# A change to a kernel

A Trainium2 kernel in raw Bass. Each change is traced through the code before it is run; then its result is given, and at the end why.

## The inputs

From the reference program:

~~~python
kernel_name = 'mk_conv_preact_d1_conv_nchw512_a931c7'
_drawn_inputs = setup_inputs
def setup_inputs(seed: int = 0):
    np.random.seed(seed)
    _w = jnp.asarray
    def _rec_inputs():
        import jax
        import jax.numpy as jnp
        _gk = jax.random.key(seed)
        x = -7.109e-05 + 0.9999 * jax.random.normal(jax.random.fold_in(_gk, 1), (8, 512, 128, 128), jnp.float32)
        return x
    x = _rec_inputs()
    def _L0_conv_setup():
        import jax, jax.numpy as jnp
        import numpy as np
        GROUPS = 32
        C = 512
        CG = C // GROUPS
        B, H, W = (8, 128, 128)
        EPS = 1e-05
        def _gn(x, w, b):
            m = jnp.mean(x, axis=(2, 3), keepdims=True)
            v = jnp.mean((x - m) ** 2, axis=(2, 3), keepdims=True)
            xn = (x - m) * jax.lax.rsqrt(v + EPS)
            return xn * w[None, :, None, None] + b[None, :, None, None]
        def _conv1x1(x, w, b):
            return jnp.einsum('nchw,oc->nohw', x, w) + b[None, :, None, None]
        key = jax.random.key(seed)
        ks = jax.random.split(key, 12)
        s = lambda k, shape: jax.random.normal(k, shape, dtype=jnp.float32) * 0.05
        return {'x': jax.random.normal(ks[0], (B, C, H, W), dtype=jnp.float32), 'w_cc': s(ks[1], (CG, 2 * CG)), 'b_cc': s(ks[2], (CG,)), 'gn1_w': jnp.ones((CG,), jnp.float32), 'gn1_b': jnp.zeros((CG,), jnp.float32), 'w_s1': s(ks[3], (CG, CG)), 'b_s1': s(ks[4], (CG,)), 'w_ph': s(ks[5], (CG, CG)), 'b_ph': s(ks[6], (CG,)), 'w_pw': s(ks[7], (CG, CG)), 'b_pw': s(ks[8], (CG,)), 'w_s3': s(ks[9], (CG, CG, 3, 3)), 'b_s3': s(ks[10], (CG,)), 'gn2_w': jnp.ones((CG,), jnp.float32), 'gn2_b': jnp.zeros((CG,), jnp.float32)}
    _L0_conv_all = _L0_conv_setup()
    _L0_conv_in = {k: v for k, v in _L0_conv_all.items() if k in ('w_cc', 'b_cc', 'gn1_w', 'gn1_b', 'w_s1', 'b_s1', 'w_ph', 'b_ph', 'w_pw', 'b_pw', 'w_s3', 'b_s3', 'gn2_w', 'gn2_b', )}
    del _L0_conv_all
    return {
        "x": x,
        "L0_conv_w_cc": _L0_conv_in["w_cc"],
        "L0_conv_b_cc": _L0_conv_in["b_cc"],
        "L0_conv_gn1_w": _L0_conv_in["gn1_w"],
        "L0_conv_gn1_b": _L0_conv_in["gn1_b"],
        "L0_conv_w_s1": _L0_conv_in["w_s1"],
        "L0_conv_b_s1": _L0_conv_in["b_s1"],
        "L0_conv_w_ph": _L0_conv_in["w_ph"],
        "L0_conv_b_ph": _L0_conv_in["b_ph"],
        "L0_conv_w_pw": _L0_conv_in["w_pw"],
        "L0_conv_b_pw": _L0_conv_in["b_pw"],
        "L0_conv_w_s3": _L0_conv_in["w_s3"],
        "L0_conv_b_s3": _L0_conv_in["b_s3"],
        "L0_conv_gn2_w": _L0_conv_in["gn2_w"],
        "L0_conv_gn2_b": _L0_conv_in["gn2_b"],
    }
def setup_inputs(seed=0):
    import zlib
    import numpy as np
    out = dict(_drawn_inputs(seed))
    spreads = {'L0_conv_gn1_w': (1.0, 0.2),
     'L0_conv_gn1_b': (0.0, 0.8),
     'L0_conv_gn2_w': (1.0, 0.6),
     'L0_conv_gn2_b': (0.0, 0.8)}
    factors = {'L0_conv_w_s1': 22.983,
     'L0_conv_b_s1': 8.0,
     'L0_conv_w_ph': 8.0,
     'L0_conv_b_ph': 8.0,
     'L0_conv_w_pw': 8.0,
     'L0_conv_b_pw': 8.0,
     'L0_conv_b_s3': 64.0}
    for name, (base, spread) in spreads.items():
        noise = np.random.default_rng([zlib.crc32(name.encode()), seed]).standard_normal(out[name].shape)
        drawn = base * np.exp(spread * noise) if base else spread * noise
        out[name] = jnp.asarray(drawn.astype(out[name].dtype))
    for name, factor in factors.items():
        out[name] = (out[name] * factor).astype(out[name].dtype)
    return out
~~~

## The kernel

This version passes the check below.

~~~python
from contextlib import ExitStack
import concourse.bass as bass
from concourse import mybir
F32 = mybir.dt.float32
BF16 = mybir.dt.bfloat16
ALU = mybir.AluOpType
ACT = mybir.ActivationFunctionType
AX_X = mybir.AxisListType.X
P = 128
N, C, HT, W = 8, 512, 128, 128
CG = 16
RB = P // CG
NB = HT // RB
GROUPS = N * C // CG
PIX = HT * W
WP = W + 2
UNITS = GROUPS // 2
XS = 4
EPS = 1e-5
KW = 3
HALO = 2 * CG * KW
HALF = 2
BB = 4
RUN = (NB - 2) * WP + W
ACT_BANDS = 14
W_LOADS = 6
PER = 4
def conv_attention(nc, x, by_channel, wconv, same_channel, row_masks, halo_mask, out):
    x_g = x.rearrange("n (g c) (b r) w -> (n g) r c b w", c=CG, r=RB)
    out_g = out.rearrange("n (g c) (b r) w -> (n g) r c b w", c=CG, r=RB)
    with ExitStack() as ctx:
        def sb(name, shape, dt=F32):
            return ctx.enter_context(nc.sbuf_tensor(name, shape, dt))
        def psum(name, shape):
            return ctx.enter_context(nc.psum_tensor(name, shape, F32))
        def sem(name):
            return ctx.enter_context(nc.semaphore(name))
        xt = sb("xt", [P, XS, 2, NB, W])
        gated = sb("gated", [P, 2, 2, NB, WP])
        halo = sb("halo", [HALO, 2, 2, NB * WP])
        sp_buf = sb("sp_buf", [P, 4, NB, W])
        junk = sb("junk", [P, 3, NB * W], BF16)
        weights = sb("weights", [P, by_channel.shape[1]])
        whalo_in = sb("whalo_in", [HALO, CG])
        masks = sb("masks", [P, 3, RB])
        hmask = sb("hmask", [HALO, RB])
        W_conv = sb("W_conv", [P, KW, P])
        w_part = sb("w_part", [P, 2, KW, P])
        W_halo = sb("W_halo", [HALO, P])
        W_s1h = sb("W_s1h", [P, P])
        W_s1w = sb("W_s1w", [P, P])
        W_rows = sb("W_rows", [P, P])
        W_cols = sb("W_cols", [P, P])
        b_pos = sb("b_pos", [P, 2])
        W_ph = sb("W_ph", [P, P])
        W_pw = sb("W_pw", [P, P])
        W_gap = sb("W_gap", [P, P])
        W_gmp = sb("W_gmp", [P, P])
        M_all = sb("M_all", [P, P])
        M_chan = sb("M_chan", [P, P])
        S_chan = sb("S_chan", [P, P])
        sums = sb("sums", [P, 2, 2, NB + W])
        sums_n = sb("sums_n", [P, 2, 2, NB + W])
        tot = sb("tot", [P, 2, 2])
        mx = sb("mx", [P, 2, 2])
        mx_x = sb("mx_x", [P, 2, 2, RB])
        gmx = sb("gmx", [P, 2, 2])
        gap_n = sb("gap_n", [P, 2, 2])
        gmx_n = sb("gmx_n", [P, 2, 2])
        gap_s = sb("gap_s", [P, 2, 2])
        negm = sb("negm", [P, 4, 2])
        ssq = sb("ssq", [P, 2, 2])
        var_e = sb("var_e", [P, 2, 2])
        rstd = sb("rstd", [P, 4, 2])
        gate_h = sb("gate_h", [P, 2, 2, NB])
        gate_hr = sb("gate_hr", [P, 2, 2, NB])
        gate_w = sb("gate_w", [P, 2, 2, W])
        ch = sb("ch", [P, 10, 2])
        cgate = sb("cgate", [P, 2, 2])
        kfac = sb("kfac", [P, 4, 2])
        consts = sb("consts", [P, 8])
        ssum2 = sb("ssum2", [P, 4, 2])
        share2 = sb("share2", [P, 4, 2])
        negm2 = sb("negm2", [P, 4])
        ssq2 = sb("ssq2", [P, 4])
        var2_e = sb("var2_e", [P, 4])
        rstd2 = sb("rstd2", [P, 4])
        scale2 = sb("scale2", [P, 4])
        sh2 = sb("sh2", [P, 4])
        bias2 = sb("bias2", [P, 4])
        conv_ps = psum("conv_ps", [P, 2, HALF * BB, W])
        norm_ps = psum("norm_ps", [P, 512])
        pos_ps = psum("pos_ps", [P, 512])
        gn2_ps = psum("gn2_ps", [P, 512])
        cw_ps = psum("cw_ps", [P, 512])
        w_in = sem("w_in")
        w_dve = sem("w_dve")
        w_pe = sem("w_pe")
        w_pool = sem("w_pool")
        x_in = [[sem(f"x_in{s}{j}") for j in range(2)] for s in range(XS)]
        halo_in = [[sem(f"halo_in{s}{j}") for j in range(2)] for s in range(2)]
        stored = [sem(f"stored{s}") for s in range(4)]
        sums_done = sem("sums_done")
        tot_done = sem("tot_done")
        mx_done = sem("mx_done")
        mxx_done = sem("mxx_done")
        mean_mm = sem("mean_mm")
        negm_done = sem("negm_done")
        sq_done = sem("sq_done")
        var_mm = sem("var_mm")
        var_done = sem("var_done")
        rstd_done = sem("rstd_done")
        sn_done = sem("sn_done")
        pos_mm = sem("pos_mm")
        gates_done = sem("gates_done")
        ghr_done = sem("ghr_done")
        gp_act = sem("gp_act")
        gp_dve = sem("gp_dve")
        mod_done = sem("mod_done")
        conv_mm = sem("conv_mm")
        evac = sem("evac")
        mean2_mm = sem("mean2_mm")
        negm2_done = sem("negm2_done")
        sq2_done = sem("sq2_done")
        var2_mm = sem("var2_mm")
        var2_done = sem("var2_done")
        aff2 = sem("aff2")
        sig2 = sem("sig2")
        fin_a = sem("fin_a")
        final = sem("final")
        mxs_mm = sem("mxs_mm")
        gmx_done = sem("gmx_done")
        cin = sem("cin")
        ch_mm = sem("ch_mm")
        ch_done = sem("ch_done")
        cgn = sem("cgn")
        cgate_done = sem("cgate_done")
        kfac_done = sem("kfac_done")
        def later(n, first):
            return not isinstance(n, int) or n >= first
        def real(u):
            return not isinstance(u, int) or 0 <= u < UNITS
        def turns(eng, body):
            first, last = 1, (UNITS - 4) // PER
            for t in range(-3, first * PER):
                body(t, t % PER)
            with eng.Fori(first, last) as turn:
                for q in range(PER):
                    body(turn * PER + q, q)
            for t in range(last * PER, UNITS + 1):
                body(t, t % PER)
        ends = [0]
        for k in (2 * CG, KW * 3 * CG, CG, CG, CG, len(_VECS)):
            ends.append(ends[-1] + k)
        wcc_rep, wconv_rep, ws1_rep, wph_rep, wpw_rep, vec = [
            weights[:, i:e] for i, e in zip(ends[:-1], ends[1:])]
        wcc_rep = wcc_rep.rearrange("p (s o) -> p s o", s=2)
        wconv_rep = wconv_rep.rearrange("p (kw kh o) -> p kw kh o", kw=KW, kh=3)
        V = {n: vec[:, i:i + 1] for i, n in enumerate(_VECS)}
        block = ctx.enter_context(nc.Block())
        @block.sync
        def _(sp):
            sp.dma_start(weights[:].rearrange("p k -> p () k"), by_channel.rearrange("c k -> c () k").to_broadcast(
                [CG, RB, by_channel.shape[1]])).then_inc(w_in, 16)
            hv = wconv.rearrange("c (kw kh o) -> (c kw) kh o", kw=KW, kh=3)
            sp.dma_start(whalo_in[0:HALO // 2, :], hv[:, 0, :]).then_inc(w_in, 16)
            sp.dma_start(whalo_in[HALO // 2:HALO, :], hv[:, 2, :]).then_inc(w_in, 16)
            sp.dma_start(S_chan[:, :], same_channel).then_inc(w_in, 16)
            sp.dma_start(masks[:], row_masks).then_inc(w_in, 16)
            sp.dma_start(hmask[:, :], halo_mask).then_inc(w_in, 16)
            def body(t, q):
                u, s = t - 1, (q - 1) % XS
                v, vs = t + 3, (q + 3) % XS
                h, hs = t + 1, (q + 1) % 2
                def group(rows, n):
                    size = CG * PIX
                    at = n * size if isinstance(n, int) else sp.snap(n * size)
                    first = rows[0, 0]
                    return [bass.AP(tensor=first.tensor, offset=at + r * W, ap=[list(d) for d in first.ap])
                            for r in range(RB)]
                def load(j):
                    if real(v):
                        come = group(x_g, 2 * v + j)
                        if later(v, XS):
                            sp.wait_ge(final, 2 * (v - XS) + j + 1)
                        for r in range(RB):
                            sp.dma_start(xt[r:P:RB, vs, j], come[r]).then_inc(x_in[vs][j], 16)
                def store(j):
                    if real(u):
                        g = 2 * (s % 2) + j
                        to = group(out_g, 2 * u + j)
                        sp.wait_ge(final, 2 * u + j + 1)
                        for r in range(RB):
                            sp.dma_start(to[r], sp_buf[r:P:RB, g]).then_inc(stored[g], 16)
                def halo_rows(j):
                    if real(h):
                        flat = gated[:, hs, j].rearrange("p b w -> p (b w)")
                        sp.wait_ge(mod_done, 2 * h + j + 1)
                        for side in range(2):
                            row = RB - 1 if side == 0 else 0
                            src = flat[row:P:RB, 0:NB * WP]
                            at = 0 if side == 0 else WP
                            shifts = bass.AP(tensor=src.tensor, offset=src.offset + at,
                                             ap=[list(src.ap[0]), [1, KW], [1, RUN]])
                            to = WP if side == 0 else 0
                            sp.dma_start(halo[side * CG * KW:(side + 1) * CG * KW, hs, j, to:to + RUN],
                                         shifts).then_inc(halo_in[hs][j], 16)
                load(0)
                store(0)
                halo_rows(0)
                halo_rows(1)
                load(1)
                store(1)
            turns(sp, body)
            for g in range(4):
                sp.wait_ge(stored[g], 16 * RB * (GROUPS // 4))
        @block.gpsimd
        def _(pool):
            nc.gpsimd.memset(M_all[:, :], 1.0 / (CG * PIX)).then_inc(w_pool, 1)
            for i, value in enumerate((-0.5, 1.0 / (NB * W), 1.0, EPS)):
                nc.gpsimd.memset(consts[:, 2 * i:2 * i + 2], value).then_inc(w_pool, 1)
            nc.gpsimd.memset(halo[:], 0.0).then_inc(w_pool, 1)
            pool.wait_ge(w_pool, 6)
            pool.wait_ge(w_in, 16 * W_LOADS)
            def affine2(u, s, j):
                g = 2 * (s % 2) + j
                n = 2 * u + j
                pool.wait_ge(var2_done, n + 1)
                if later(n, 4):
                    pool.wait_ge(sig2, n - 3)
                nc.gpsimd.tensor_tensor(rstd2[:, g:g + 1], var2_e[:, g:g + 1], consts[:, 0:1],
                                        ALU.pow).then_inc(aff2, 1)
                pool.wait_ge(aff2, 4 * n + 1)
                nc.gpsimd.tensor_tensor(scale2[:, g:g + 1], rstd2[:, g:g + 1], V["gn2_w"],
                                        ALU.mult).then_inc(aff2, 1)
                pool.wait_ge(aff2, 4 * n + 2)
                nc.gpsimd.tensor_tensor(sh2[:, g:g + 1], scale2[:, g:g + 1], negm2[:, g:g + 1],
                                        ALU.mult).then_inc(aff2, 1)
                pool.wait_ge(aff2, 4 * n + 3)
                nc.gpsimd.tensor_tensor(bias2[:, g:g + 1], sh2[:, g:g + 1], V["gn2_b"],
                                        ALU.add).then_inc(aff2, 1)
            def channel_in(u, s):
                d = s % 2
                pool.wait_ge(tot_done, u + 1)
                if later(u, 2):
                    pool.wait_ge(ch_mm, u - 1)
                nc.gpsimd.tensor_tensor(gap_s[:, d], tot[:, d], consts[:, 2:4], ALU.mult).then_inc(cin, 1)
                pool.wait_ge(cin, 3 * u + 1)
                pool.wait_ge(negm_done, u + 1)
                nc.gpsimd.tensor_tensor(gap_n[:, d], gap_s[:, d], negm[:, s], ALU.add).then_inc(cin, 1)
                pool.wait_ge(gmx_done, u + 1)
                nc.gpsimd.tensor_tensor(gmx_n[:, d], gmx[:, d], negm[:, s], ALU.add).then_inc(cin, 1)
            def channel_norm(u, s):
                pool.wait_ge(ch_done, u + 1)
                if later(u, 1):
                    pool.wait_ge(cgate_done, u)
                nc.gpsimd.tensor_tensor(ch[:, 1], ch[:, 0], V["b_cc"].to_broadcast([P, 2]), ALU.add).then_inc(cgn, 1)
                pool.wait_ge(cgn, 9 * u + 1)
                nc.gpsimd.tensor_tensor(ch[:, 2], ch[:, 1], consts[:, 4:6], ALU.mult).then_inc(cgn, 1)
                pool.wait_ge(cgn, 9 * u + 2)
                nc.gpsimd.tensor_tensor(ch[:, 3], ch[:, 1], ch[:, 2], ALU.subtract).then_inc(cgn, 1)
                pool.wait_ge(cgn, 9 * u + 3)
                nc.gpsimd.tensor_tensor(ch[:, 4], ch[:, 3], ch[:, 3], ALU.mult).then_inc(cgn, 1)
                pool.wait_ge(cgn, 9 * u + 4)
                nc.gpsimd.tensor_tensor(ch[:, 5], ch[:, 4], consts[:, 6:8], ALU.add).then_inc(cgn, 1)
                pool.wait_ge(cgn, 9 * u + 5)
                nc.gpsimd.tensor_tensor(ch[:, 6], ch[:, 5], consts[:, 0:2], ALU.pow).then_inc(cgn, 1)
                pool.wait_ge(cgn, 9 * u + 6)
                nc.gpsimd.tensor_tensor(ch[:, 7], ch[:, 3], ch[:, 6], ALU.mult).then_inc(cgn, 1)
                pool.wait_ge(cgn, 9 * u + 7)
                nc.gpsimd.tensor_tensor(ch[:, 8], ch[:, 7], V["gn1_w"].to_broadcast([P, 2]), ALU.mult).then_inc(cgn, 1)
                pool.wait_ge(cgn, 9 * u + 8)
                nc.gpsimd.tensor_tensor(ch[:, 9], ch[:, 8], V["gn1_b"].to_broadcast([P, 2]), ALU.add).then_inc(cgn, 1)
            def body(t, q):
                a, sa = t + 1, (q + 1) % XS
                b, sb_ = t - 1, (q - 1) % XS
                if real(a):
                    pool.wait_ge(var_done, a + 1)
                    if later(a, 4):
                        pool.wait_ge(final, 2 * (a - XS) + 2)
                    nc.gpsimd.tensor_tensor(rstd[:, sa], var_e[:, sa % 2], consts[:, 0:2],
                                            ALU.pow).then_inc(rstd_done, 1)
                if real(b):
                    affine2(b, sb_, 1)
                if real(a):
                    channel_in(a, sa)
                    channel_norm(a, sa)
                if real(t):
                    affine2(t, q, 0)
                if real(a):
                    pool.wait_ge(cgate_done, a + 1)
                    pool.wait_ge(rstd_done, a + 1)
                    nc.gpsimd.tensor_tensor(kfac[:, sa], cgate[:, sa % 2], rstd[:, sa],
                                            ALU.mult).then_inc(kfac_done, 1)
            turns(pool, body)
        @block.scalar
        def _(act):
            act.wait_ge(w_in, 16 * W_LOADS)
            act.wait_ge(w_pool, 6)
            def evacuate(u, s, h):
                j, k = h // 2, h % 2
                g = 2 * (s % 2) + j
                act.wait_ge(conv_mm, 4 * u + h + 1)
                if k == 0:
                    if later(u, 2):
                        act.wait_ge(stored[g], 8 * RB * (u - s % 2))
                nc.scalar.activation(sp_buf[:, g, k * 8:k * 8 + 8], conv_ps[:, h % 2], ACT.Identity,
                                     bias=V["b_s3"], accum_out=ssum2[:, g, k:k + 1]).then_inc(evac, 1)
            def square2(u, s, j):
                g = 2 * (s % 2) + j
                n = 2 * u + j
                act.wait_ge(mean2_mm, n + 1)
                if later(n, 4):
                    act.wait_ge(aff2, 4 * (n - 4) + 4)
                nc.scalar.activation(share2[:, g], gn2_ps[:, 0:2], ACT.Copy, scale=-1.0,
                                     accum_out=negm2[:, g:g + 1]).then_inc(negm2_done, 1)
                act.wait_ge(negm2_done, n + 1)
                act.wait_ge(evac, 2 * n + 2)
                if later(n, 1):
                    act.wait_ge(sq2_done, n)
                nc.scalar.activation(junk[:, 2], sp_buf[:, g].rearrange("p b w -> p (b w)"), ACT.Square,
                                     bias=negm2[:, g:g + 1], accum_out=ssq2[:, g:g + 1]).then_inc(sq2_done, 1)
            def variance2(u, s, j):
                g = 2 * (s % 2) + j
                n = 2 * u + j
                act.wait_ge(var2_mm, n + 1)
                if later(n, 4):
                    act.wait_ge(aff2, 4 * (n - 4) + 1)
                nc.scalar.activation(var2_e[:, g:g + 1], gn2_ps[:, 2:3], ACT.Identity,
                                     bias=consts[:, 6:7]).then_inc(var2_done, 1)
            def spatial_gate(u, s, j):
                g = 2 * (s % 2) + j
                n = 2 * u + j
                act.wait_ge(aff2, 4 * n + 4)
                act.wait_ge(sq2_done, n + 1)
                flat = sp_buf[:, g].rearrange("p b w -> p (b w)")
                nc.scalar.activation(flat, flat, ACT.Sigmoid, scale=scale2[:, g:g + 1],
                                     bias=bias2[:, g:g + 1]).then_inc(sig2, 1)
            def body(t, q):
                a, sa = t + 1, (q + 1) % XS
                da = sa % 2
                b, sb_ = t - 1, (q - 1) % XS
                if real(b):
                    evacuate(b, sb_, 3)
                if real(a):
                    act.wait_ge(mean_mm, a + 1)
                    if later(a, 4):
                        act.wait_ge(final, 2 * (a - XS) + 2)
                    nc.scalar.activation(negm[:, sa], norm_ps[:, 0:2], ACT.Copy, scale=-1.0).then_inc(negm_done, 1)
                    act.wait_ge(negm_done, a + 1)
                    for j in range(2):
                        act.wait_ge(x_in[sa][j], 4 * RB * (a - sa) + 16 * RB)
                        if later(a, 1):
                            act.wait_ge(sq_done, 2 * a + j - 1)
                        nc.scalar.activation(junk[:, j], xt[:, sa, j].rearrange("p b w -> p (b w)"), ACT.Square,
                                             bias=negm[:, sa, j:j + 1],
                                             accum_out=ssq[:, da, j:j + 1]).then_inc(sq_done, 1)
                if real(b):
                    square2(b, sb_, 1)
                if real(t):
                    evacuate(t, q, 0)
                if real(a):
                    pos = pos_ps[:, 0:2 * (NB + W)].rearrange("p (j n) -> p j n", j=2)
                    act.wait_ge(pos_mm, a + 1)
                    act.wait_ge(rstd_done, a + 1)
                    for j in range(2):
                        nc.scalar.activation(gate_h[:, da, j], pos[:, j, 0:NB], ACT.Sigmoid,
                                             scale=rstd[:, sa, j:j + 1], bias=b_pos[:, 0:1]).then_inc(gates_done, 1)
                    if later(a, 2):
                        act.wait_ge(gp_dve, 2 * (a - 1))
                    for j in range(2):
                        nc.scalar.activation(gate_w[:, da, j], pos[:, j, NB:NB + W], ACT.Sigmoid,
                                             scale=rstd[:, sa, j:j + 1], bias=b_pos[:, 1:2]).then_inc(gates_done, 1)
                def gate_products(j):
                    if real(a):
                        act.wait_ge(ghr_done, a + 1)
                        act.wait_ge(gates_done, 4 * a + 4)
                        if later(a, 2):
                            act.wait_ge(conv_mm, 4 * (a - 2) + 4)
                        for i in range(ACT_BANDS):
                            ins = nc.scalar.activation(gated[:, da, j, i, 1:1 + W], gate_w[:, da, j], ACT.Copy,
                                                       scale=gate_hr[:, da, j, i:i + 1])
                        ins.then_inc(gp_act, 1)
                if real(b):
                    variance2(b, sb_, 1)
                gate_products(0)
                if real(t):
                    evacuate(t, q, 1)
                gate_products(1)
                if real(b):
                    spatial_gate(b, sb_, 1)
                if real(t):
                    square2(t, q, 0)
                if real(a):
                    act.wait_ge(cgn, 9 * a + 9)
                    if later(a, 2):
                        act.wait_ge(kfac_done, a - 1)
                    nc.scalar.activation(cgate[:, da], ch[:, 9], ACT.Sigmoid).then_inc(cgate_done, 1)
                if real(t):
                    evacuate(t, q, 2)
                    variance2(t, q, 0)
                    spatial_gate(t, q, 0)
            turns(act, body)
        @block.vector
        def _(dve):
            made = [0]
            def link(ins):
                made[0] += 1
                ins.then_inc(w_dve, 1)
                dve.wait_ge(w_dve, made[0])
            dve.wait_ge(w_in, 16 * W_LOADS)
            def expand(dst, rep, mask, parts=P):
                link(nc.vector.tensor_tensor(dst.rearrange("p (o r) -> p o r", r=RB),
                                             rep.unsqueeze(2).to_broadcast([parts, CG, RB]),
                                             mask.unsqueeze(1).to_broadcast([parts, CG, RB]), ALU.mult))
            for kw in range(KW):
                expand(W_conv[:, kw], wconv_rep[:, kw, 1], masks[:, 1])
                for i, kh in enumerate((0, 2)):
                    expand(w_part[:, i, kw], wconv_rep[:, kw, kh], masks[:, kh])
                    link(nc.vector.tensor_tensor(W_conv[:, kw], W_conv[:, kw], w_part[:, i, kw], ALU.add))
            expand(W_halo[:, :], whalo_in[:, :], hmask[:, :], HALO)
            expand(W_s1h[:, :], ws1_rep[:, :], masks[:, 1])
            expand(W_ph[:, :], wph_rep[:, :], masks[:, 1])
            expand(W_pw[:, :], wpw_rep[:, :], masks[:, 1])
            expand(W_gmp[:, :], wcc_rep[:, 1], masks[:, 1])
            for dst, rep in ((W_s1w, ws1_rep[:, :]), (W_gap, wcc_rep[:, 0])):
                link(nc.vector.tensor_scalar(dst[:, :].rearrange("p (o r) -> p o r", r=RB),
                                             rep.unsqueeze(2).to_broadcast([P, CG, RB]), 1.0 / RB, None, ALU.mult))
            link(nc.vector.tensor_scalar(M_chan[:, :], S_chan[:, :], 1.0 / PIX, None, ALU.mult))
            dve.wait_ge(w_pe, 1)
            link(nc.vector.tensor_copy(W_rows[:, :], pos_ps[:, 0:P]))
            link(nc.vector.tensor_copy(W_cols[:, :], pos_ps[:, P:2 * P]))
            link(nc.vector.tensor_tensor(b_pos[:, :], pos_ps[:, 2 * P:2 * P + 2], vec[:, 4:6], ALU.add))
            for s in range(2):
                for col in (0, WP - 1):
                    link(nc.vector.memset(gated[:, s, :, :, col:col + 1], 0.0))
            def finish(u, s, j):
                g = 2 * (s % 2) + j
                n = 2 * u + j
                flat = sp_buf[:, g].rearrange("p b w -> p (b w)")
                xf = xt[:, s, j].rearrange("p b w -> p (b w)")
                dve.wait_ge(sig2, n + 1)
                nc.vector.scalar_tensor_tensor(flat, xf, negm[:, s, j:j + 1], flat, ALU.add, ALU.mult).then_inc(fin_a, 1)
                dve.wait_ge(fin_a, n + 1)
                dve.wait_ge(kfac_done, u + 1)
                nc.vector.scalar_tensor_tensor(flat, flat, kfac[:, s, j:j + 1], xf, ALU.mult, ALU.add).then_inc(final, 1)
            def body(t, q):
                a, sa = t + 1, (q + 1) % XS
                da = sa % 2
                b, sb_ = t - 1, (q - 1) % XS
                c, sc = t + 2, (q + 2) % XS
                dc = sc % 2
                if real(b):
                    finish(b, sb_, 0)
                if real(a):
                    dve.wait_ge(negm_done, a + 1)
                    if later(a, 2):
                        dve.wait_ge(pos_mm, a - 1)
                    for j in range(2):
                        nc.vector.tensor_scalar(sums_n[:, da, j, 0:NB], sums[:, da, j, 0:NB], 1.0 / W,
                                                negm[:, sa, j:j + 1], ALU.mult, ALU.add)
                        ins = nc.vector.tensor_scalar(sums_n[:, da, j, NB:], sums[:, da, j, NB:], 1.0 / NB,
                                                      negm[:, sa, j:j + 1], ALU.mult, ALU.add)
                    ins.then_inc(sn_done, 1)
                def row_sums(j):
                    if real(c):
                        if later(c, 2):
                            dve.wait_ge(sn_done, c - 1)
                        dve.wait_ge(x_in[sc][j], 4 * RB * (c - sc) + 16 * RB)
                        nc.vector.tensor_reduce(sums[:, dc, j, 0:NB], xt[:, sc, j], AX_X,
                                                ALU.add).then_inc(sums_done, 1)
                def column_sums(j):
                    if real(c):
                        nc.vector.tensor_reduce(sums[:, dc, j, NB:], xt[:, sc, j].rearrange("p b w -> p w b"), AX_X,
                                                ALU.add).then_inc(sums_done, 1)
                def modulate(j):
                    if real(a):
                        dve.wait_ge(gp_act, 2 * a + j + 1)
                        dve.wait_ge(gp_dve, 2 * a + j + 1)
                        nc.vector.scalar_tensor_tensor(gated[:, da, j, :, 1:1 + W], xt[:, sa, j],
                                                       negm[:, sa, j:j + 1], gated[:, da, j, :, 1:1 + W],
                                                       ALU.add, ALU.mult).then_inc(mod_done, 1)
                row_sums(0)
                if real(a):
                    dve.wait_ge(mxs_mm, a + 1)
                    if later(a, 2):
                        dve.wait_ge(cin, 3 * (a - 1))
                    nc.vector.tensor_reduce(gmx[:, da], cw_ps[:, 0:2 * RB].rearrange("p (j r) -> p j r", j=2),
                                            AX_X, ALU.max).then_inc(gmx_done, 1)
                    dve.wait_ge(var_mm, a + 1)
                    if later(a, 2):
                        dve.wait_ge(rstd_done, a - 1)
                    nc.vector.tensor_scalar(var_e[:, da], norm_ps[:, 2:4], EPS, None, ALU.add).then_inc(var_done, 1)
                row_sums(1)
                if real(c):
                    dve.wait_ge(sums_done, 4 * c + 2)
                    if later(c, 2):
                        dve.wait_ge(cin, 3 * (c - 2) + 1)
                    nc.vector.tensor_reduce(tot[:, dc], sums[:, dc, :, 0:NB], AX_X, ALU.add).then_inc(tot_done, 1)
                if real(a):
                    dve.wait_ge(gates_done, 4 * a + 4)
                    dve.wait_ge(rstd_done, a + 1)
                    if later(a, 2):
                        dve.wait_ge(gp_act, 2 * (a - 1))
                    nc.vector.tensor_tensor(gate_hr[:, da], gate_h[:, da],
                                            rstd[:, sa].unsqueeze(2).to_broadcast([P, 2, NB]),
                                            ALU.mult).then_inc(ghr_done, 1)
                    dve.wait_ge(ghr_done, a + 1)
                    if later(a, 2):
                        dve.wait_ge(conv_mm, 4 * (a - 2) + 4)
                    for j in range(2):
                        nb = NB - ACT_BANDS
                        nc.vector.tensor_tensor(gated[:, da, j, ACT_BANDS:, 1:1 + W],
                                                gate_w[:, da, j].unsqueeze(1).to_broadcast([P, nb, W]),
                                                gate_hr[:, da, j, ACT_BANDS:].unsqueeze(2).to_broadcast([P, nb, W]),
                                                ALU.mult).then_inc(gp_dve, 1)
                column_sums(0)
                column_sums(1)
                if real(a):
                    dve.wait_ge(ch_mm, a + 1)
                    if later(a, 1):
                        dve.wait_ge(cgn, 9 * (a - 1) + 1)
                    nc.vector.tensor_tensor(ch[:, 0], cw_ps[:, 16:18], rstd[:, sa], ALU.mult).then_inc(ch_done, 1)
                if real(c):
                    if later(c, 1):
                        dve.wait_ge(mxx_done, c)
                    nc.vector.tensor_reduce(mx[:, dc], xt[:, sc].rearrange("p j b w -> p j (b w)"), AX_X,
                                            ALU.max).then_inc(mx_done, 1)
                    dve.wait_ge(mx_done, c + 1)
                    if later(c, 2):
                        dve.wait_ge(mxs_mm, c - 1)
                    nc.vector.tensor_tensor(mx_x[:, dc], mx[:, dc].unsqueeze(2).to_broadcast([P, 2, RB]),
                                            masks[:, 1].unsqueeze(1).to_broadcast([P, 2, RB]),
                                            ALU.mult).then_inc(mxx_done, 1)
                modulate(0)
                modulate(1)
                if real(b):
                    finish(b, sb_, 1)
            turns(dve, body)
        @block.tensor
        def _(pe):
            pe.wait_ge(w_dve, 23)
            nc.tensor.matmul(pos_ps[:, 0:P], W_s1h[:, :], W_ph[:, :], start=True, stop=True)
            nc.tensor.matmul(pos_ps[:, P:2 * P], W_s1w[:, :], W_pw[:, :], start=True, stop=True)
            nc.tensor.matmul(pos_ps[:, 2 * P:2 * P + 1], W_ph[:, :], V["b_s1"], start=True, stop=True)
            nc.tensor.matmul(pos_ps[:, 2 * P + 1:2 * P + 2], W_pw[:, :], V["b_s1"], start=True,
                             stop=True).then_inc(w_pe, 1)
            pe.wait_ge(w_dve, 26)
            pe.wait_ge(w_pool, 6)
            pos = pos_ps[:, 0:2 * (NB + W)].rearrange("p (j n) -> p j n", j=2)
            def mm(ps, lhsT, rhs, start=True, stop=True):
                return nc.tensor.matmul(ps, lhsT, rhs, start=start, stop=stop)
            def body(t, q):
                a, sa = t + 1, (q + 1) % XS
                da = sa % 2
                b, sb_ = t - 1, (q - 1) % XS
                def mean():
                    if real(a):
                        pe.wait_ge(tot_done, a + 1)
                        if later(a, 1):
                            pe.wait_ge(var_done, a)
                        mm(norm_ps[:, 0:2], M_all[:, :], tot[:, da]).then_inc(mean_mm, 1)
                def maxima():
                    if real(a):
                        pe.wait_ge(mxx_done, a + 1)
                        if later(a, 1):
                            pe.wait_ge(ch_done, a)
                        mm(cw_ps[:, 0:2 * RB], S_chan[:, :], mx_x[:, da].rearrange("p j r -> p (j r)")).then_inc(mxs_mm, 1)
                def mean2(u, s, j):
                    if real(u):
                        g = 2 * (s % 2) + j
                        n = 2 * u + j
                        pe.wait_ge(evac, 2 * n + 2)
                        if later(n, 1):
                            pe.wait_ge(var2_done, n)
                        mm(gn2_ps[:, 0:2], M_chan[:, :], ssum2[:, g]).then_inc(mean2_mm, 1)
                def var2(u, s, j):
                    if real(u):
                        g = 2 * (s % 2) + j
                        n = 2 * u + j
                        pe.wait_ge(sq2_done, n + 1)
                        pe.wait_ge(negm2_done, n + 1)
                        mm(gn2_ps[:, 2:3], M_chan[:, :], ssq2[:, g:g + 1]).then_inc(var2_mm, 1)
                def variance():
                    if real(a):
                        pe.wait_ge(sq_done, 2 * a + 2)
                        pe.wait_ge(negm_done, a + 1)
                        mm(norm_ps[:, 2:4], M_all[:, :], ssq[:, da]).then_inc(var_mm, 1)
                def positions():
                    if real(a):
                        pe.wait_ge(sn_done, a + 1)
                        if later(a, 1):
                            pe.wait_ge(gates_done, 4 * a)
                        mm(pos[:, :, 0:NB], W_rows[:, :], sums_n[:, da, :, 0:NB])
                        mm(pos[:, :, NB:NB + W], W_cols[:, :], sums_n[:, da, :, NB:]).then_inc(pos_mm, 1)
                def channel():
                    if real(a):
                        pe.wait_ge(cin, 3 * a + 3)
                        pe.wait_ge(gmx_done, a + 1)
                        mm(cw_ps[:, 16:18], W_gap[:, :], gap_n[:, da], stop=False)
                        mm(cw_ps[:, 16:18], W_gmp[:, :], gmx_n[:, da], start=False).then_inc(ch_mm, 1)
                def conv(h, first, last):
                    if not real(t):
                        return
                    j, k = h // 2, h % 2
                    d = q % 2
                    if first == 0:
                        pe.wait_ge(mod_done, 2 * t + j + 1)
                        if later(4 * t + h, 2):
                            pe.wait_ge(evac, 4 * t + h - 1)
                    for i in range(first, last):
                        w, bank = i // 2, i % 2
                        band = (2 * k + bank) * BB
                        o = conv_ps[:, h % 2, bank * BB:(bank + 1) * BB]
                        if w < KW:
                            mm(o, W_conv[:, w], gated[:, d, j, band:band + BB, w:w + W],
                               start=w == 0, stop=False)
                        else:
                            if bank == 0:
                                pe.wait_ge(halo_in[d][j], 16 * (t - d) + 32)
                            rows = halo[:, d, j].rearrange("p (b w) -> p b w", w=WP)
                            ins = mm(o, W_halo[:, :], rows[:, band:band + BB, 0:W], start=False)
                    if last == 8:
                        ins.then_inc(conv_mm, 1)
                mean()
                conv(0, 0, 2)
                mean2(b, sb_, 1)
                conv(0, 2, 4)
                maxima()
                conv(0, 4, 7)
                variance()
                conv(0, 7, 8)
                positions()
                conv(1, 0, 1)
                var2(b, sb_, 1)
                conv(1, 1, 7)
                channel()
                conv(1, 7, 8)
                conv(2, 0, 3)
                mean2(t, q, 0)
                conv(2, 3, 8)
                conv(3, 0, 4)
                var2(t, q, 0)
                conv(3, 4, 8)
            turns(pe, body)
_VECS = ["b_cc", "gn1_w", "gn1_b", "b_s1", "b_ph", "b_pw", "b_s3", "gn2_w", "gn2_b"]
def kernel(**inputs):
    import numpy as np
    import concourse.bacc as bacc
    from concourse.bass_utils import run_bass_kernel_spmd
    def get(name):
        return np.asarray(inputs["L0_conv_" + name])
    r = np.arange(P) % RB
    o = np.arange(RB)
    same_channel = (np.arange(P)[:, None] // RB == np.arange(P)[None, :] // RB).astype(np.float32)
    row_masks = np.stack([o[None, :] == (r[:, None] + 1 - kh) for kh in range(3)], 1).astype(np.float32)
    halo_mask = np.zeros((HALO, RB), np.float32)
    halo_mask[:HALO // 2, 0] = 1
    halo_mask[HALO // 2:, RB - 1] = 1
    wconv = get("w_s3").transpose(1, 3, 2, 0).reshape(CG, KW * 3 * CG)
    arrays = {
        "x": np.asarray(inputs["x"]),
        "by_channel": np.concatenate([get("w_cc").reshape(CG, 2, CG).transpose(2, 1, 0).reshape(CG, 2 * CG),
                                      wconv, get("w_s1"), get("w_ph").T, get("w_pw").T,
                                      np.stack([get(n) for n in _VECS], 1)], 1),
        "wconv": wconv,
        "same_channel": same_channel,
        "row_masks": row_masks.reshape(P, 3 * RB),
        "halo_mask": halo_mask,
    }
    arrays = {f"in_{n}": np.ascontiguousarray(a) for n, a in arrays.items()}
    nc = bacc.Bacc("TRN2", target_bir_lowering=False, num_devices=1)
    t = {n[3:]: nc.dram_tensor(n, a.shape, mybir.dt.from_np(a.dtype), kind="ExternalInput").ap()
         for n, a in arrays.items()}
    out = nc.dram_tensor("out_0", (N, C, HT, W), F32, kind="ExternalOutput").ap()
    conv_attention(nc, t["x"], t["by_channel"], t["wconv"],
                   t["same_channel"], t["row_masks"], t["halo_mask"], out)
    res = run_bass_kernel_spmd(nc, [arrays], core_ids=[0])
    return res.results[0]["out_0"]
~~~

## The check

Each version is built for the chip and then run in the instruction-level simulator with its race detector on. The run must end, and the outputs must be finite and agree with the reference within bounds. A version can fail by a data race, a semaphore race, a deadlock, NaN or inf, wrong values, a read of memory that it has not written, or a refusal by the build. The simulator fills memory that was never written with NaN and refuses most reads of bytes that still belong to an earlier tile.

## Change 1, to the kernel above

~~~diff
--- before.py
+++ after.py
@@ -44,6 +44,7 @@
         whalo_in = sb("whalo_in", [HALO, CG])
         masks = sb("masks", [P, 3, RB])
         hmask = sb("hmask", [HALO, RB])
+        mask_pix = sb("mask_pix", [P, RB])
         W_conv = sb("W_conv", [P, KW, P])
         w_part = sb("w_part", [P, 2, KW, P])
         W_halo = sb("W_halo", [HALO, P])
@@ -63,7 +64,7 @@
         sums_n = sb("sums_n", [P, 2, 2, NB + W])
         tot = sb("tot", [P, 2, 2])
         mx = sb("mx", [P, 2, 2])
-        mx_x = sb("mx_x", [P, 2, 2, RB])
+        spread_in = sb("spread_in", [P, 2, 2 + 2 * RB])
         gmx = sb("gmx", [P, 2, 2])
         gap_n = sb("gap_n", [P, 2, 2])
         gmx_n = sb("gmx_n", [P, 2, 2])
@@ -79,7 +80,7 @@
         cgate = sb("cgate", [P, 2, 2])
         kfac = sb("kfac", [P, 4, 2])
         consts = sb("consts", [P, 8])
-        ssum2 = sb("ssum2", [P, 4, 2])
+        ssum2_first = sb("ssum2_first", [P, 2, 2])
         share2 = sb("share2", [P, 4, 2])
         negm2 = sb("negm2", [P, 4])
         ssq2 = sb("ssq2", [P, 4])
@@ -120,6 +121,7 @@
         conv_mm = sem("conv_mm")
         evac = sem("evac")
         mean2_mm = sem("mean2_mm")
+        spread_mm = sem("spread_mm")
         negm2_done = sem("negm2_done")
         sq2_done = sem("sq2_done")
         var2_mm = sem("var2_mm")
@@ -128,7 +130,6 @@
         sig2 = sem("sig2")
         fin_a = sem("fin_a")
         final = sem("final")
-        mxs_mm = sem("mxs_mm")
         gmx_done = sem("gmx_done")
         cin = sem("cin")
         ch_mm = sem("ch_mm")
@@ -140,6 +141,8 @@
             return not isinstance(n, int) or n >= first
         def real(u):
             return not isinstance(u, int) or 0 <= u < UNITS
+        def ssum2(s, j):
+            return ssum2_first[:, s % 2] if j == 0 else spread_in[:, s % 2, 0:2]
         def turns(eng, body):
             first, last = 1, (UNITS - 4) // PER
             for t in range(-3, first * PER):
@@ -157,6 +160,8 @@
         wcc_rep = wcc_rep.rearrange("p (s o) -> p s o", s=2)
         wconv_rep = wconv_rep.rearrange("p (kw kh o) -> p kw kh o", kw=KW, kh=3)
         V = {n: vec[:, i:i + 1] for i, n in enumerate(_VECS)}
+        MAXIMA = slice(2, 2 + 2 * RB)
+        VAR2 = slice(2 + 2 * RB, 3 + 2 * RB)
         block = ctx.enter_context(nc.Block())
         @block.sync
         def _(sp):
@@ -305,11 +310,14 @@
                     if later(u, 2):
                         act.wait_ge(stored[g], 8 * RB * (u - s % 2))
                 nc.scalar.activation(sp_buf[:, g, k * 8:k * 8 + 8], conv_ps[:, h % 2], ACT.Identity,
-                                     bias=V["b_s3"], accum_out=ssum2[:, g, k:k + 1]).then_inc(evac, 1)
+                                     bias=V["b_s3"], accum_out=ssum2(s, j)[:, k:k + 1]).then_inc(evac, 1)
             def square2(u, s, j):
                 g = 2 * (s % 2) + j
                 n = 2 * u + j
-                act.wait_ge(mean2_mm, n + 1)
+                if j == 0:
+                    act.wait_ge(mean2_mm, u + 1)
+                else:
+                    act.wait_ge(spread_mm, u + 3)
                 if later(n, 4):
                     act.wait_ge(aff2, 4 * (n - 4) + 4)
                 nc.scalar.activation(share2[:, g], gn2_ps[:, 0:2], ACT.Copy, scale=-1.0,
@@ -326,7 +334,7 @@
                 act.wait_ge(var2_mm, n + 1)
                 if later(n, 4):
                     act.wait_ge(aff2, 4 * (n - 4) + 1)
-                nc.scalar.activation(var2_e[:, g:g + 1], gn2_ps[:, 2:3], ACT.Identity,
+                nc.scalar.activation(var2_e[:, g:g + 1], gn2_ps[:, VAR2], ACT.Identity,
                                      bias=consts[:, 6:7]).then_inc(var2_done, 1)
             def spatial_gate(u, s, j):
                 g = 2 * (s % 2) + j
@@ -427,6 +435,7 @@
                 link(nc.vector.tensor_scalar(dst[:, :].rearrange("p (o r) -> p o r", r=RB),
                                              rep.unsqueeze(2).to_broadcast([P, CG, RB]), 1.0 / RB, None, ALU.mult))
             link(nc.vector.tensor_scalar(M_chan[:, :], S_chan[:, :], 1.0 / PIX, None, ALU.mult))
+            link(nc.vector.tensor_scalar(mask_pix[:, :], masks[:, 1], float(PIX), None, ALU.mult))
             dve.wait_ge(w_pe, 1)
             link(nc.vector.tensor_copy(W_rows[:, :], pos_ps[:, 0:P]))
             link(nc.vector.tensor_copy(W_cols[:, :], pos_ps[:, P:2 * P]))
@@ -453,6 +462,11 @@
                 if real(b):
                     finish(b, sb_, 0)
                 if real(a):
+                    dve.wait_ge(spread_mm, a + 1)
+                    if later(a, 2):
+                        dve.wait_ge(cin, 3 * (a - 1))
+                    nc.vector.tensor_reduce(gmx[:, da], gn2_ps[:, MAXIMA].rearrange("p (j r) -> p j r", j=2),
+                                            AX_X, ALU.max).then_inc(gmx_done, 1)
                     dve.wait_ge(negm_done, a + 1)
                     if later(a, 2):
                         dve.wait_ge(pos_mm, a - 1)
@@ -482,11 +496,6 @@
                                                        ALU.add, ALU.mult).then_inc(mod_done, 1)
                 row_sums(0)
                 if real(a):
-                    dve.wait_ge(mxs_mm, a + 1)
-                    if later(a, 2):
-                        dve.wait_ge(cin, 3 * (a - 1))
-                    nc.vector.tensor_reduce(gmx[:, da], cw_ps[:, 0:2 * RB].rearrange("p (j r) -> p j r", j=2),
-                                            AX_X, ALU.max).then_inc(gmx_done, 1)
                     dve.wait_ge(var_mm, a + 1)
                     if later(a, 2):
                         dve.wait_ge(rstd_done, a - 1)
@@ -520,7 +529,7 @@
                     dve.wait_ge(ch_mm, a + 1)
                     if later(a, 1):
                         dve.wait_ge(cgn, 9 * (a - 1) + 1)
-                    nc.vector.tensor_tensor(ch[:, 0], cw_ps[:, 16:18], rstd[:, sa], ALU.mult).then_inc(ch_done, 1)
+                    nc.vector.tensor_tensor(ch[:, 0], cw_ps[:, 0:2], rstd[:, sa], ALU.mult).then_inc(ch_done, 1)
                 if real(c):
                     if later(c, 1):
                         dve.wait_ge(mxx_done, c)
@@ -528,9 +537,9 @@
                                             ALU.max).then_inc(mx_done, 1)
                     dve.wait_ge(mx_done, c + 1)
                     if later(c, 2):
-                        dve.wait_ge(mxs_mm, c - 1)
-                    nc.vector.tensor_tensor(mx_x[:, dc], mx[:, dc].unsqueeze(2).to_broadcast([P, 2, RB]),
-                                            masks[:, 1].unsqueeze(1).to_broadcast([P, 2, RB]),
+                        dve.wait_ge(spread_mm, c - 1)
+                    nc.vector.tensor_tensor(spread_in[:, dc, 2:].rearrange("p (j r) -> p j r", j=2), mx[:, dc].unsqueeze(2).to_broadcast([P, 2, RB]),
+                                            mask_pix[:, :].unsqueeze(1).to_broadcast([P, 2, RB]),
                                             ALU.mult).then_inc(mxx_done, 1)
                 modulate(0)
                 modulate(1)
@@ -539,13 +548,13 @@
             turns(dve, body)
         @block.tensor
         def _(pe):
-            pe.wait_ge(w_dve, 23)
+            pe.wait_ge(w_dve, 24)
             nc.tensor.matmul(pos_ps[:, 0:P], W_s1h[:, :], W_ph[:, :], start=True, stop=True)
             nc.tensor.matmul(pos_ps[:, P:2 * P], W_s1w[:, :], W_pw[:, :], start=True, stop=True)
             nc.tensor.matmul(pos_ps[:, 2 * P:2 * P + 1], W_ph[:, :], V["b_s1"], start=True, stop=True)
             nc.tensor.matmul(pos_ps[:, 2 * P + 1:2 * P + 2], W_pw[:, :], V["b_s1"], start=True,
                              stop=True).then_inc(w_pe, 1)
-            pe.wait_ge(w_dve, 26)
+            pe.wait_ge(w_dve, 27)
             pe.wait_ge(w_pool, 6)
             pos = pos_ps[:, 0:2 * (NB + W)].rearrange("p (j n) -> p j n", j=2)
             def mm(ps, lhsT, rhs, start=True, stop=True):
@@ -560,27 +569,35 @@
                         if later(a, 1):
                             pe.wait_ge(var_done, a)
                         mm(norm_ps[:, 0:2], M_all[:, :], tot[:, da]).then_inc(mean_mm, 1)
-                def maxima():
-                    if real(a):
-                        pe.wait_ge(mxx_done, a + 1)
-                        if later(a, 1):
-                            pe.wait_ge(ch_done, a)
-                        mm(cw_ps[:, 0:2 * RB], S_chan[:, :], mx_x[:, da].rearrange("p j r -> p (j r)")).then_inc(mxs_mm, 1)
-                def mean2(u, s, j):
-                    if real(u):
-                        g = 2 * (s % 2) + j
-                        n = 2 * u + j
-                        pe.wait_ge(evac, 2 * n + 2)
-                        if later(n, 1):
-                            pe.wait_ge(var2_done, n)
-                        mm(gn2_ps[:, 0:2], M_chan[:, :], ssum2[:, g]).then_inc(mean2_mm, 1)
+                def spread():
+                    if real(b) or real(a):
+                        lo = 0 if real(b) else 2
+                        hi = 2 + 2 * RB if real(a) else 2
+                        if real(b):
+                            pe.wait_ge(evac, 4 * b + 4)
+                            pe.wait_ge(var2_done, 2 * b + 1)
+                        if real(a):
+                            pe.wait_ge(mxx_done, a + 1)
+                            if later(a, 1):
+                                pe.wait_ge(gmx_done, a)
+                        mm(gn2_ps[:, lo:hi], M_chan[:, :], spread_in[:, da, lo:hi]).then_inc(spread_mm, 1)
+                def mean2_first():
+                    if real(t):
+                        pe.wait_ge(evac, 4 * t + 2)
+                        if not real(b):
+                            pe.wait_ge(gmx_done, a + 1)
+                        else:
+                            pe.wait_ge(var2_done, 2 * t)
+                        mm(gn2_ps[:, 0:2], M_chan[:, :], ssum2_first[:, q % 2]).then_inc(mean2_mm, 1)
                 def var2(u, s, j):
                     if real(u):
                         g = 2 * (s % 2) + j
                         n = 2 * u + j
                         pe.wait_ge(sq2_done, n + 1)
                         pe.wait_ge(negm2_done, n + 1)
-                        mm(gn2_ps[:, 2:3], M_chan[:, :], ssq2[:, g:g + 1]).then_inc(var2_mm, 1)
+                        if j == 1 and real(a):
+                            pe.wait_ge(gmx_done, a + 1)
+                        mm(gn2_ps[:, VAR2], M_chan[:, :], ssq2[:, g:g + 1]).then_inc(var2_mm, 1)
                 def variance():
                     if real(a):
                         pe.wait_ge(sq_done, 2 * a + 2)
@@ -596,9 +613,10 @@
                 def channel():
                     if real(a):
                         pe.wait_ge(cin, 3 * a + 3)
-                        pe.wait_ge(gmx_done, a + 1)
-                        mm(cw_ps[:, 16:18], W_gap[:, :], gap_n[:, da], stop=False)
-                        mm(cw_ps[:, 16:18], W_gmp[:, :], gmx_n[:, da], start=False).then_inc(ch_mm, 1)
+                        if later(a, 1):
+                            pe.wait_ge(ch_done, a)
+                        mm(cw_ps[:, 0:2], W_gap[:, :], gap_n[:, da], stop=False)
+                        mm(cw_ps[:, 0:2], W_gmp[:, :], gmx_n[:, da], start=False).then_inc(ch_mm, 1)
                 def conv(h, first, last):
                     if not real(t):
                         return
@@ -624,10 +642,8 @@
                         ins.then_inc(conv_mm, 1)
                 mean()
                 conv(0, 0, 2)
-                mean2(b, sb_, 1)
-                conv(0, 2, 4)
-                maxima()
-                conv(0, 4, 7)
+                spread()
+                conv(0, 2, 7)
                 variance()
                 conv(0, 7, 8)
                 positions()
@@ -637,7 +653,7 @@
                 channel()
                 conv(1, 7, 8)
                 conv(2, 0, 3)
-                mean2(t, q, 0)
+                mean2_first()
                 conv(2, 3, 8)
                 conv(3, 0, 4)
                 var2(t, q, 0)
~~~

### Trace

1. The hunks, in order:
   - `mask_pix` [P, RB] is new in SBUF.
   - `mx_x` gives way to `spread_in` [P, 2, 18].
   - `ssum2` [P,4,2] gives way to `ssum2_first` [P,2,2] and a helper `ssum2(s, j)`.
   - Semaphore `spread_mm` replaces `mxs_mm`.
   - Slices `MAXIMA` (2:18) and `VAR2` (18:19) of `gn2_ps` are named.
   - ACT: `accum_out` moves, `square2` waits on `mean2_mm` or `spread_mm`, `variance2` reads column 18.
   - DVE: one more `link`; `gmx` moves to just after `finish(b, sb_, 0)` and reads `gn2_ps`; `ch[:, 0]` reads `cw_ps[:, 0:2]`; the maxima go to `spread_in`.
   - PE: constants 24 and 27; `spread()` merges `maxima` and the second `mean2`; `mean2_first`, `var2` and `channel` get other waits.

2. Setup counts. The `kw` loop makes 3 × 5 = 15 links, then `W_halo` 16, four expands to 20, two 1/RB scalings to 22, `M_chan` 23, `mask_pix` 24. The wait of 24 covers everything the first matmuls read, and the three links after `w_pe` end at 27. `mask_pix` is linked before the body reads it. The counts agree.

3. Values. `M_chan` is `S_chan / PIX` and `mask_pix` is `masks[:, 1] * PIX` with PIX = 16384, a power of two. Each column of `spread_in[..., 2:]` has one nonzero row per channel, so the product returns the plain maximum. The shape is 2 + 16 = 18 columns, in one bank, and `VAR2` is column 18, outside it.

4. `spread_mm` counts. The first call with work is t = -1 (a = 0): count 1. At t = 0 it is 2; at t = 1 (a = 2, b = 0) it is 3. After iteration t the count is t + 2 = a + 1 = b + 3. DVE waits for a + 1, ACT for `u + 3`. At t = 127 only b is real and the count is 129 = 126 + 3; at t = 128 it is 130 = 127 + 3. `mean2_mm` is now raised once per unit, t + 1, matching `u + 1`. These close.

5. Which half of `spread_in`? PE reads `spread_in[:, da]` with da the parity of t + 1, equal to that of b = t - 1. ACT fills columns 0:2 with `s % 2` of unit b, DVE fills 2:18 with `dc` of the same unit a. `evac` at 4b + 4 and `mxx_done` at a + 1 cover both writers. With b unreal, `lo = 2`, so no unwritten column is read.

6. Reuse of these buffers. `evacuate(t, q, 2)` overwrites the columns of unit t - 2, read by `spread` of iteration t - 1; ACT already passed `act.wait_ge(spread_mm, u + 3)` for that unit. `ssum2_first` is guarded likewise by the `mean2_mm` wait of unit t - 2. DVE's write for c waits `spread_mm` at c - 1, the spread of a = c - 2. No overwrite comes early.

7. Deadlock? At t, `spread` needs `evac` 4t (ACT's first step of t, fed by PE's previous trip), `var2_done` 2b + 1 (ACT's previous trip), `mxx_done` a + 1 (DVE's previous trip) and `gmx_done` a (DVE's previous trip). DVE's `gmx` comes after `finish(b, sb_, 0)`, which needs `sig2` from ACT's previous trip. `var2(b, sb_, 1)` needs `gmx_done` a + 1, early in DVE's trip. Every edge points backwards or to an earlier place in the trip, so no cycle appears.

8. `channel()`. The removed `maxima` carried `ch_done`; that wait now stands in `channel`. `gmx_done` is dropped there, but `gmx_n` was made after it and `cin` 3a + 3 covers `gmx_n`. Only PE and DVE use `cw_ps`. The pair of accumulating matmuls is adjacent with nothing else opening the bank.

9. PE writes into `gn2_ps` against readers. `spread` waits the earlier `gmx` read and `var2_done` 2b + 1. `var2(b, sb_, 1)` waits `sq2_done`, `negm2_done` and `gmx_done` a + 1. `mean2_first` waits `var2_done` 2t, or at t = 0 `gmx_done` 2. `var2(t, q, 0)` follows ACT's read of the mean. At t = 127 and 128 the final maxima read was already waited for at t = 126. Every PE write is ordered after all reads of the bank.

10. ACT and DVE both read this bank now; before, only ACT did. Are their reads ordered with each other? The one `spread` matmul raises `spread_mm`. DVE then reads `gn2_ps[:, MAXIMA]` after `dve.wait_ge(spread_mm, a + 1)` and a `cin` wait about unit a - 2. ACT reads `gn2_ps[:, 0:2]` after `act.wait_ge(spread_mm, u + 3)`, which is the same value, and an `aff2` wait on older work. For t = 4 both wait for 6. No ACT wait before `square2(b, sb_, 1)` names `gmx_done` or anything derived from gmx of unit a, and DVE's `gmx` waits for no `negm2_done` of (b, 1).

11. Does something else separate them? ACT between `evacuate(b, sb_, 3)` and the mean read runs `negm` and two 2048-element squares; DVE runs two 2048-element passes of `finish` before `gmx`. Both sequences take several microseconds and start from nearby events, so neither program fixes which comes first. The `variance2` reads are separated: that of (b, 1) comes after `var2`, which waits for `gmx`, and that of (b, 0) comes before `spread`.

12. Is a read against a read a fault? The Trainium skill's PSUM page states that two engines on one bank and quadrant at once collide, ScalarE read against VectorE read included and disjoint columns included, with wrong data returned. The columns 0:2 and 2:18 lie in one 2 KiB bank across all quadrants. The passing version kept each such pair ordered: `norm_ps` is read by ACT, then PE waits `negm_done` before the write whose result DVE reads.

13. Other operands: DVE's reduce has one PSUM input, ACT's accumulator goes to SBUF, and fp32 is used throughout. SBUF changes by a few dozen bytes. These are legal.

14. Weighing. Counts, buffer reuse, values and progress all hold. The one open pair is the mean read on ACT and the maxima read on DVE, released by the same increment in the same bank with nothing between them. It is a bank conflict by the stated rule, met from t = 1 on. It is possible rather than certain to overlap, and a check that counts only pairs with a write would let it through. The forecast is a PSUM bank conflict, with a pass as the close alternative.

Verdict before the run: it fails with a data race (chance of passing: 44 in 100).

### Result

The version failed with a data race.

~~~text
PsumBankConflict: PSUM bank conflict (core 0): DVE READ(gn2_ps) and the earlier Activation READ(gn2_ps) both use PSUM bank 6, partitions 0-31, and nothing orders them: the earlier instruction is Activation instruction #84 and engine DVE is only synchronized with Activation instructions through #80.
Prior Instruction I-2105 : ACT Activation wait:S[spread_mm]>=3 out=[dt.float32@share2_set+2:[[8, 128], [1, 2]], dt.float32@negm2_set+1:[[4, 128], [1, 1]]] in=[dt.float32@gn2_ps_set:[[512, 128], [1, 2]], 0, -1, 0] func=ActivationFunctionType.Copy  update:S[negm2_done]++1
Current Instruction I-3468 : DVE TensorReduce wait:S[cin]>=3 out=[dt.float32@gmx_set:[[4, 128], [1, 2]]] in=[dt.float32@gn2_ps_set+2:[[512, 128], [8, 2], [1, 8]]] op=AluOpType.max axis=AxisListType.X  update:S[gmx_done]++1
~~~

## Trying a fix

Step 10 found it: bank 6 is `gn2_ps`, I-2105 is ACT's mean read after `spread_mm` >= 3, and I-3468 is DVE's `gmx` reduce. DVE is synchronized with Activation only through #80, not #84. ACT must wait for the `gmx` count of unit u + 2, where it exists.

~~~diff
--- before.py
+++ after.py
@@ -319,4 +319,6 @@
                 else:
                     act.wait_ge(spread_mm, u + 3)
+                    if real(u + 2):
+                        act.wait_ge(gmx_done, u + 3)
                 if later(n, 4):
                     act.wait_ge(aff2, 4 * (n - 4) + 4)
~~~

Unit a is u + 2, so `gmx_done` at u + 3 puts ACT's mean read after DVE's maxima read; `real` drops the wait in the last two trips. The new risk is a deadlock, but `gmx` needs `sig2` and `kfac_done` from earlier trips and a `spread` fed by ACT's first `evacuate`, all before this wait. Other reads of the bank are separated by PE's waits. A hidden second fault remains the smaller chance. Chance of passing: 90 in 100.

The patched version passed the check.

The run confirms that no conflict is left that the check counts and that the new wait closes no cycle; the patched version was not run on a chip. The patch cures the fault by ordering ACT's second mean read after DVE's maxima read. It gives up their overlap: that ACT read now also waits for `finish(b, sb_, 0)`, which precedes the reduce in DVE's program. The merged matmul stays.

## Why change 1 failed

Two reads of one PSUM bank and quadrant by different engines need an order, on disjoint columns too: the check counts them, and the Trainium skill's PSUM page lists ScalarE-read with VectorE-read as a collision. Before the change DVE read the maxima from `cw_ps`, which ACT never touched. If the reads overlap, a chip raises an error and can return wrong data, by that page; not run.

The trace in hindsight. The forecast was right. Steps 10 and 12 decided it, and both hold. Step 13's "fp32 is used throughout" is true of the operands that the change touches, not of the whole kernel, since `junk` is `BF16`. The result settles the doubt in step 14 about "a check that counts only pairs with a write": read against read is counted. The message asks only for missing order, so the timing estimate in step 11 was not needed. The patched version passes with one more wait, which agrees with step 14 that counts, buffer reuse, values and progress hold.

To carry over. When a change merges two matmul outputs into one PSUM bank, list every engine that reads that bank and check that each pair of readers on different engines that meet in one 32-partition quadrant is ordered, directly or through a chain of semaphore waits, disjoint columns and read-only pairs included.
